# A change to a kernel

A Trainium2 kernel in raw Bass. Each change is traced through the code before it is run; then its result is given, and at the end why.

## The inputs

From the reference program:

~~~python
kernel_name = 'mk_adj_resnorm_d4_adj_r2_9172c1'
~~~

The reference program's inputs, by name, type and shape:

~~~text
x: float32 [4096, 128]
adj: float32 [4096, 4096]
L0_gnn_kernel: float32 [128, 128]
L0_gnn_bias: float32 [128]
L0_gnn_beta: float32 [4096]
L1_gnn_W1: float32 [128, 20]
L1_gnn_b1: float32 [20]
L1_gnn_W2: float32 [20, 20]
L1_gnn_b2: float32 [20]
L1_gnn_W3: float32 [20, 128]
L1_gnn_b3: float32 [128]
L2_gnn_W: float32 [128, 128]
L2_gnn_b: float32 [128]
L3_gnn_W_l: float32 [128, 128]
L3_gnn_W_r: float32 [128, 128]
L3_gnn_W_h: float32 [128, 128]
L3_gnn_W_g: float32 [128, 128]
L3_gnn_gamma: float32 [1]
~~~

## The kernel

This version passes the check below. Parts that the changes do not touch are left out, as marked.

~~~python
from contextlib import ExitStack
import numpy as np
import concourse.bass as bass
from concourse import mybir
F32 = mybir.dt.float32
F32R = mybir.dt.float32r
ALU = mybir.AluOpType
ACT = mybir.ActivationFunctionType
AX_X = mybir.AxisListType.X
P = 128
N = 4096
D = 128
H = 20
NB = N // P
CB = 4
CW = CB * P
NC = NB // CB
GB = 2
NG = NB // GB
RB = 4
NS = NG - RB // GB
# ... lines 22 to 32 stand in the diff
HL = 4
XP = 4
EPS = 1e-5
LAST_HALF = (2, 3)
SQRT_GUARD = 1e-8
QB = 2
QW = QB * P
NQ = NB // QB
NSTEP = NB // 2
# ... lines 42 to 48 stand in the diff
    "vw": (3,), "xfin": (5,), "mm1": range(6), "rr": (0,), "mm2": (1, 2), "tx": (0, 3), "mu": (0, 3),
}
def done(stage, s, c):
    return c + (1 + NC * sum(q < s for q in STAGES[stage]))
def build(nc, adj_s, adj_r, x_dram, beta_in, ident_in, comb_in, w, out):
    with ExitStack() as ctx:
        def sb(name, shape, dt=F32, on=ctx):
            return on.enter_context(nc.sbuf_tensor(name, shape, dt))
        def bank(name):
            return ctx.enter_context(nc.psum_tensor(name, [P, CW], F32))
# ... lines 59 to 65 stand in the diff
        w3 = sb("w3", [2 * H, D])
        w_l2 = sb("w_l2", [P, D])
        w_q, w_k, w_h, w_g = (sb(n, [P, D]) for n in ("w_q", "w_k", "w_h", "w_g"))
        bias0 = sb("bias0", [P, D])
        bias3, bias_l2 = sb("bias3", [1, D]), sb("bias_l2", [1, D])
        b1, b2 = sb("b1", [H, 1]), sb("b2", [H, 1])
# ... lines 72 to 78 stand in the diff
        ve, std, rstd, nmr = (sb(n, [P, CB]) for n in ("ve", "std", "rstd", "nmr"))
        mv_all = sb("mv_all", [P, NB * 2])
        x = sb("x", [P, NB * D])
        v = sb("v", [P, NB * D])
        st_hi = sb("st_hi", [P, NB * D], F32R)
        with ExitStack() as narrow:
            kept_part = sb("kept_part", [P, NC * CW], F32, narrow)
        st_lo = sb("st_lo", [P, NB * D], F32R)
        with ExitStack() as swp:
            resident = sb("resident", [P, NC * RW], F32, swp)
            raw = sb("raw", [P, RAW, TW], F32, swp)
            t_hi = sb("t_hi", [P, HL, TW], F32R, swp)
            t_lo = sb("t_lo", [P, HL, TW], F32R, swp)
            at = sb("at", [P, CW], F32, swp)
            xt = sb("xt", [P, CW], F32, swp)
            xb = sb("xb", [P, CW], F32, swp)
            xs = sb("xs", [P, CW], F32, swp)
            xn = sb("xn", [P, CW], F32, swp)
            bx = sb("bx", [P, CW], F32, swp)
            rsum = sb("rsum", [P, TW], F32, swp)
        with ExitStack() as att:
# ... lines 100 to 109 left out
            mx = [sb(f"mx{i}", [P, QB * NC], F32, att) for i in range(2)]
# ... lines 111 to 116 left out
            ve_a, std_a, rstd_a, nmr_a = (sb(n, [P, NB], F32, att) for n in ("ve_a", "std_a", "rstd_a", "nmr_a"))
        acc = [bank("acc0"), bank("acc1")]
        rs = [bank("rs0"), bank("rs1")]
        e0, e1, e2, e3 = (bank(f"e{i}") for i in range(4))
        def sem(name):
            return ctx.enter_context(nc.semaphore(name))
        past_wait = sem("past_wait")
        const_in, memset_done, out_done = sem("const_in"), sem("memset_done"), sem("out_done")
        x_in = [sem(f"x_in{i}") for i in range(XP)]
        raw_in = [sem(f"raw_in{i}") for i in range(RAW)]
        res_in = sem("res_in")
        hi_done, lo_done, pe_tile, pe_acc, sum_done = sem("hi_done"), sem("lo_done"), sem("pe_tile"), sem("pe_acc"), sem("sum_done")
        st_hi_done, st_lo_done = sem("st_hi_done"), sem("st_lo_done")
        kept_done = sem("kept_done")
        S = {k: sem(f"s_{k}") for k in STAGES}
        (k_mm, k_hi_done, k_lo_done, q_mm, q_hi_done, q_lo_done, s_mm, s_copied, max_done, negmax,
         exped, t_mm, ph_done, pl_done, pv_mm, bt_done, oh_mm, ct_done, og_mm, lsum_done, lrec_done,
         lg_done, o1_done, o2_done, sa_done, ga_done, mva_done, fin_ve, fin_std, fin_rc, fin_nmr,
         fin_x, fin_xa) = (sem(n) for n in (
# ... lines 136 to 138 left out
        def cols(t, c, width=CW):
            return t[:, c * width:(c + 1) * width] if isinstance(c, int) else t[:, bass.ds(c * width, width)]
        def blocks(ap, n=CB):
            return ap.rearrange("p (b f) -> p b f", b=n)
        def spread(ap, n=CB, width=D):
            return ap.unsqueeze(2).broadcast_to([P, n, width])
        def over_blocks(ap, n=CB):
            return ap.unsqueeze(1).broadcast_to([P, n, D])
        def chunks(eng, step):
            for s in range(NSWEEP):
                step(s, 0, 0)
                step(s, 1, 1)
                with eng.Fori(0, (NC - 2) // 2) as i:
                    step(s, i * 2 + 2, 0)
                    step(s, i * 2 + 3, 1)
        def tile_blocks(s, g):
            return GB - 1 if s in LAST_HALF and g == NS - 1 else GB
        def first(c):
            return isinstance(c, int) and c == 0
        def before(s, c):
            return (s - 1, NC - 1) if first(c) else (s, c - 1)
        def tile_no(s, c, g):
            return c * NS + (NC * NS * s + g)
        def landed(s, c, g):
            per = (NS - 1 - g % RAW) // RAW + 1
            return c * (16 * per) + 16 * (per * NC * s + g // RAW + 1)
        def wait_slot(sp, s, c, g):
            if g >= RAW:
                qs, qc, qg = s, c, g - RAW
# ... lines 168 to 178 stand in the diff
            return t[:, g * GB * D:(g + 1) * GB * D]
        def block_of(t, b):
            return t[:, b * D:(b + 1) * D]
        def pairs(eng, pair):
            pair(0, 0, True, False)
            pair(1, 1, False, False)
            with eng.Fori(0, (NQ - 4) // 2) as i:
# ... lines 186 to 192 left out
        LN_PARTS = ((0, NB - 2 * QB), (NB - 2 * QB, NB))
# ... lines 194 to 205 left out
                  (gamma, w["L3_gnn_gamma"].partition_broadcast(P)), (beta, beta_in)]
        n_const = 16 * len(consts)
        def kept_block(c):
            return cols(kept_part, c)
        def alone(eng):
            eng.sem_inc(past_wait, 1)
        def source(s):
            return x if s in (0, 5) else v
        def wait_source(eng, s, g):
            if s == 0:
                eng.wait_ge(x_in[g * XP // NG], 16)
            elif s in (1, 2, 3):
                eng.wait_ge(S["uw"], done("uw", s - 1, g * GB // CB))
            elif s == 4:
                eng.wait_ge(S["vw"], done("vw", 3, g * GB // CB))
            else:
                eng.wait_ge(S["xw"], done("xw", 4, g * GB // CB))
        block = ctx.enter_context(nc.Block())
        @block.sync
        def _(sp):
            def tile(c, g):
                return rows(adj_s, c * NS + g)
            def rows(t, n):
                return t[n] if isinstance(n, int) else t[bass.ds(n, 1)].rearrange("a p n -> (a p) n")
            def step(s, c, par):
                for g in range(NS):
                    if s == 0 and first(c):
                        if g % 2 == 0 and g < 2 * XP:
                            part = g // 2
                            sp.dma_start(cols(x, part, NB * D // XP),
                                         cols(x_dram, part, NB * D // XP)).then_inc(x_in[part], 16)
                        if g == 6:
                            for dst, src in consts:
                                sp.dma_start(dst[:, :], src).then_inc(const_in, 16)
                    if s == 0 and g == (7 if first(c) else 0):
                        if not first(c):
                            sp.wait_ge(res_in, c * 16)
                        sp.dma_start(cols(resident, c, RW), rows(adj_r, c)).then_inc(res_in, 16)
                    if not (s == 0 and first(c) and g < RAW):
                        wait_slot(sp, s, c, g)
                    n = tile_blocks(s, g) * CW
                    sp.dma_start(raw[:, g % RAW, :n], tile(c, g)[:, :n]).then_inc(raw_in[g % RAW], 16)
            chunks(sp, step)
            for n, (a, b, by_act) in enumerate(RESULT):
                if by_act:
                    sp.wait_ge(fin_xa, sum(r[2] for r in RESULT[:n]) + 1)
                else:
                    sp.wait_ge(fin_x, sum(not r[2] for r in RESULT[:n]) + 1)
                sp.dma_start(out[:, a * D:b * D], v[:, a * D:b * D]).then_inc(out_done, 16)
            sp.wait_ge(out_done, 16 * len(RESULT))
        @block.gpsimd
        def _(pool):
            nc.gpsimd.memset(v[:], 0.0).then_inc(memset_done, 1)
            pool.wait_ge(const_in, n_const)
            for part in x_in:
                pool.wait_ge(part, 16)
            def keep_old_x(s, c):
                if s == 5:
                    if first(c):
                        pool.wait_ge(S["resid"], done("resid", 4, NC - 1))
                    else:
                        pool.wait_ge(S["xfin"], done("xfin", 5, c) - 1)
                        pool.wait_ge(S["mm1"], done("mm1", 5, c) - 1)
                    pool.wait_ge(S["xw"], done("xw", 4, NC - 1))
                else:
                    if not (s == 0 and first(c)):
                        pool.wait_ge(S["resid"], done("resid", s, c) - 1)
                        pool.wait_ge(S["xw"], done("xw", s, c) - 1)
                alone(pool)
                if s == 0:
                    nc.gpsimd.tensor_tensor(blocks(xb[:, :]), blocks(cols(x, c)), over_blocks(bias0[:, :]),
                                            ALU.add).then_inc(S["xb"], 1)
                else:
                    nc.gpsimd.tensor_copy(xb[:, :], cols(x, c)).then_inc(S["xb"], 1)
            def step(s, c, par):
                has_before = not (s == 0 and first(c))
                ps, pc = before(s, c)
                if has_before and ps in STAGES["xb"]:
                    keep_old_x(ps, pc)
                if s == 0:
                    if not first(c):
                        pool.wait_ge(pe_acc, c)
                        alone(pool)
                    nc.gpsimd.tensor_tensor(blocks(bx[:, :]), blocks(cols(x, c)), spread(cols(beta, c, CB)),
                                            ALU.mult).then_inc(S["bx"], 1)
                if has_before and ps in STAGES["xw"]:
                    pool.wait_ge(S["norm"], done("norm", ps, pc))
                    alone(pool)
                    nc.gpsimd.tensor_copy(cols(x, pc), xn[:, :]).then_inc(S["xw"], 1)
            chunks(pool, step)
            keep_old_x(5, NC - 1)
# ... lines 297 to 303 stand in the diff
            def evacuate(s, c, par):
                act.wait_ge(pe_acc, c + (NC * s + 1))
                if not (s == 0 and first(c)):
# ... lines 307 to 314 stand in the diff
                    nc.scalar.activation(sq[:, :], e1[:, 0:CB], ACT.Sqrt).then_inc(S["sq"], 1)
                elif s in (1, 2):
                    act.wait_ge(S["mm1"], done("mm1", s, c))
                    nc.scalar.activation(xt[0:H, :], e2[0:H, :], ACT.Relu,
                                         bias=(b1 if s == 1 else b2)[:, 0:1]).then_inc(S["h1"], 1)
                elif s == 5:
                    act.wait_ge(S["mm1"], done("mm1", s, c))
                    nc.scalar.activation(cols(v, c), e2[:, :], ACT.Copy).then_inc(S["ht"], 1)
# ... lines 323 to 326 left out
            def normalise(s, c):
                if s in STAGES["norm"]:
                    act.wait_ge(S["rstd"], done("rstd", s, c))
                    if not (s == 0 and first(c)):
                        act.wait_ge(S["xw"], done("xw", s, c) - 1)
                    for b in range(CB):
                        i = nc.scalar.activation(block_of(xn, b), block_of(xs, b), ACT.Identity,
                                                 bias=nmr[:, b:b + 1], scale=rstd[:, b:b + 1])
                    i.then_inc(S["norm"], 1)
            def transposed(s, c):
                if s in STAGES["xt"]:
                    act.wait_ge(S["tx"], done("tx", s, c))
                    if not (s == 0 and first(c)):
                        act.wait_ge(S["mu"], done("mu", s, c) - 1)
                    nc.scalar.activation(xt[:, :], e2[:, :], ACT.Copy).then_inc(S["xt"], 1)
            def next_h(s, c):
                if s in STAGES["uw"]:
                    if s == 0:
                        act.wait_ge(S["mu"], done("mu", s, c))
                        if first(c):
# ... lines 347 to 349 left out
                    nc.scalar.activation(blocks(cols(v, c))[:, :, 0:H],
                                         e3[:, 0:CB * H].rearrange("p (b h) -> p b h", b=CB),
                                         ACT.Copy).then_inc(S["uw"], 1)
            def step(s, c, par):
# ... lines 354 to 367 stand in the diff
                        if g == 2:
                            evacuate(ps, pc, 1 - par)
                        if g == 4:
                            second(ps, pc)
                        if g == 8:
                            deviation(ps, pc)
                        if g == 10:
                            normalise(ps, pc)
                        if g == 12:
                            transposed(ps, pc)
                if has_before:
                    next_h(ps, pc)
            chunks(act, step)
            for g in range(NS, NG):
                stationary_hi(5, g)
            evacuate(5, NC - 1, 1)
            second(5, NC - 1)
            def keys_hi(c):
                act.wait_ge(k_mm, c + 1)
                nc.scalar.activation(cols(k_hi, c), (acc[0], e3)[c % 2][:, :], ACT.Copy).then_inc(k_hi_done, 1)
            def query_hi(q, par):
                act.wait_ge(q_mm, q + 1)
                nc.scalar.activation(q_hi[:, par, :], e0[:, QW:2 * QW], ACT.Copy).then_inc(q_hi_done, 1)
            def exponent(q, par, j, rb):
                if j == 0 and rb == 0 and not (isinstance(q, int) and q < 2):
# ... lines 393 to 395 left out
                part = pb[par][:, rb, j * EW:(j + 1) * EW]
                nc.scalar.activation(part, part, ACT.Exp, bias=nm[par][:, rb:rb + 1],
                                     accum_out=ls[par][:, rb * EQ + j:rb * EQ + j + 1]).then_inc(exped, 1)
            def pair(q, par, is_first, is_last):
                for k in range(NSTEP):
# ... lines 401 to 403 left out
                    nc.scalar.activation(p_hi[:, k % 2, :], (e2, e3)[k % 2][:, :], ACT.Copy).then_inc(ph_done, 1)
# ... lines 405 to 412 left out
                    if not is_first and k == 3:
                        act.wait_ge(pv_mm, q * NSTEP)
                        if not (isinstance(q, int) and q < 2):
                            act.wait_ge(oh_mm, q - 1)
                        nc.scalar.activation(bt[:, :], acc[1 - par][:, 0:QW], ACT.Copy).then_inc(bt_done, 1)
                    if not is_first and k == 7:
                        act.wait_ge(oh_mm, q)
                        nc.scalar.activation(ct[:, :], e0[:, 0:QW], ACT.Copy).then_inc(ct_done, 1)
                    if not is_last and k == 11 and not (isinstance(q, int) and q + 2 >= NQ):
                        query_hi(q + 2, par)
            def last_deviation(part):
                a, b = LN_PARTS[part]
                act.wait_ge(fin_ve, part + 1)
                nc.scalar.activation(std_a[:, a:b], ve_a[:, a:b], ACT.Sqrt).then_inc(fin_std, 1)
            def last_norm(k):
                a, b = ACT_LN[k]
                act.wait_ge(fin_nmr, 1)
                for n in range(a, b):
                    i = nc.scalar.activation(block_of(v, n), block_of(x, n), ACT.Identity,
# ... lines 432 to 434 left out
            for c in range(NC):
# ... lines 436 to 443 left out
            nc.scalar.activation(bt[:, :], acc[1][:, 0:QW], ACT.Copy).then_inc(bt_done, 1)
            act.wait_ge(oh_mm, NQ)
            nc.scalar.activation(ct[:, :], e0[:, 0:QW], ACT.Copy).then_inc(ct_done, 1)
            last_deviation(1)
# ... lines 448 to 469 stand in the diff
                nc.vector.tensor_tensor(rsum[:, 0:CW], rsum[:, 0:CW], rsum[:, CW:2 * CW],
                                        ALU.add).then_inc(S["rr"], 1)
            def stationary_lo(s, g, n):
                dve.wait_ge(st_hi_done, n + 1)
                if s in NARROW:
                    hi, src = blocks(group(st_hi, g)), blocks(group(v, g))
                    nc.vector.tensor_tensor(hi[:, :, H:2 * H], src[:, :, 0:H], hi[:, :, 0:H].bitcast(F32),
                                            ALU.subtract).then_inc(st_lo_done, 1)
                else:
                    nc.vector.tensor_tensor(group(st_lo, g), group(source(s), g), group(st_hi, g).bitcast(F32),
                                            ALU.subtract).then_inc(st_lo_done, 1)
            def degrees(s, c):
                if first(c):
                    dve.wait_ge(const_in, n_const)
                dve.wait_ge(S["sq"], done("sq", s, c))
                nc.vector.tensor_tensor(deg[:, :], e1[:, 0:CB], cols(beta, c, CB), ALU.add).then_inc(S["deg"], 1)
                nc.vector.tensor_scalar(dg2[:, :], sq[:, :], SQRT_GUARD, None, ALU.add).then_inc(S["dg2"], 1)
# ... lines 487 to 489 left out
                nc.vector.reciprocal(cols(dinv, c, CB), dg2[:, :]).then_inc(S["dinv0"], 1)
            def residual_1(s, c):
                if s in STAGES["resid"]:
                    dve.wait_ge(S["mm1"], done("mm1", s, c))
                    if not (s == 0 and first(c)):
# ... lines 495 to 500 left out
                    elif s == 3:
                        dve.wait_ge(S["xb"], done("xb", s, c))
                        nc.vector.scalar_tensor_tensor(out=xs[:, :], in0=e0[:, :], scalar=0.0, in1=xb[:, :],
# ... lines 504 to 507 left out
            def residual_2(s, c):
                if s in STAGES["resid"]:
                    dve.wait_ge(S["t1"], done("t1", s, c))
                    if s == 3:
                        nc.vector.scalar_tensor_tensor(out=xs[:, :], in0=xs[:, :], scalar=0.0, in1=xb[:, :],
                                                       op0=ALU.max, op1=ALU.add).then_inc(S["resid"], 1)
                    else:
                        dve.wait_ge(S["xb"], done("xb", s, c))
                        nc.vector.tensor_tensor(xs[:, :], xs[:, :], xb[:, :], ALU.add).then_inc(S["resid"], 1)
                elif s == 5:
                    dve.wait_ge(S["mm1"], done("mm1", s, c))
                    dve.wait_ge(S["xb"], done("xb", s, c))
                    nc.vector.tensor_tensor(cols(x, c), e0[:, :], xb[:, :], ALU.add).then_inc(S["xfin"], 1)
            def statistics(s, c):
                if s in STAGES["bst"]:
                    dve.wait_ge(S["resid"], done("resid", s, c))
                    for b in range(CB):
                        i = nc.vector.bn_stats(stats[:, b, :], block_of(xs, b))
# ... lines 526 to 540 left out
            def laplacian_h(c):
                dve.wait_ge(S["mu"], done("mu", 3, c))
                nc.vector.tensor_tensor(blocks(cols(v, c)), blocks(e3[:, :]), spread(cols(dinv, c, CB)),
                                        ALU.mult).then_inc(S["vw"], 1)
            def step(s, c, par):
# ... lines 546 to 561 stand in the diff
                        if s == 4 and first(c):
                            laplacian_h(NC - 2)
                    if has_before:
                        if g == 4:
                            residual_1(ps, pc)
                        if g == 5:
                            residual_2(ps, pc)
                        if g == 6:
                            statistics(ps, pc)
# ... lines 571 to 583 stand in the diff
                nc.vector.tensor_tensor(cols(k_lo, c), (acc[0], e3)[c % 2][:, :], cols(k_hi, c).bitcast(F32),
                                        ALU.subtract).then_inc(k_lo_done, 1)
            def query_lo(q, par):
                dve.wait_ge(q_hi_done, q + 1)
                nc.vector.tensor_tensor(q_lo[:, par, :], e0[:, QW:2 * QW], q_hi[:, par, :].bitcast(F32),
                                        ALU.subtract).then_inc(q_lo_done, 1)
            def scores(q, par, u):
                rb, j = divmod(u, NC)
                dve.wait_ge(s_mm, q * (QB * NC) + (u + 1))
                nc.vector.tensor_scalar(pb[par][:, rb, j * CW:(j + 1) * CW], rs[u % 2][:, :], 1.0, None, ALU.mult,
                                        ALU.max, accum_out=mx[par][:, u:u + 1]).then_inc(s_copied, 1)
                if j == NC - 1:
                    dve.wait_ge(s_copied, q * (QB * NC) + (u + 1))
                    nc.vector.reduce_max(mxr[:, rb:rb + 1], mx[par][:, rb * NC:(rb + 1) * NC],
# ... lines 598 to 609 left out
            def finish_add(q):
                dve.wait_ge(lg_done, q + 1)
                dve.wait_ge(og_mm, q + 1)
                nc.vector.tensor_tensor(blocks(o_s[:, :], QB), blocks(e1[:, 0:QW], QB), spread(lg[:, :], QB),
                                        ALU.mult).then_inc(o1_done, 1)
                dve.wait_ge(o1_done, q + 1)
                nc.vector.tensor_tensor(cols(x, q, QW), o_s[:, :], cols(x, q, QW), ALU.add).then_inc(o2_done, 1)
            def finish_stats(q):
# ... lines 618 to 627 left out
                nc.vector.tensor_copy(cols(mv_all, q, 2 * QB), mv_a[:, :, :].rearrange("p b t -> p (b t)")).then_inc(
                    mva_done, 1)
            def pair(q, par, is_first, is_last):
                for k in range(NSTEP):
                    dve.wait_ge(ph_done, q * NSTEP + (k + 1))
                    nc.vector.tensor_tensor(p_lo[:, k % 2, :], (e2, e3)[k % 2][:, :],
                                            p_hi[:, k % 2, :].bitcast(F32), ALU.subtract).then_inc(pl_done, 1)
# ... lines 635 to 649 left out
                    if not is_last and k == 11 and not (isinstance(q, int) and q + 2 >= NQ):
                        query_lo(q + 2, par)
            mva = mv_all[:, :].rearrange("p (b t) -> p b t", t=2)
            def last_variance(part):
                a, b = LN_PARTS[part]
                dve.wait_ge(mva_done, b // QB)
                nc.vector.tensor_scalar(ve_a[:, a:b], mva[:, a:b, 1], EPS, None, ALU.add).then_inc(fin_ve, 1)
            def last_scales(part):
                a, b = LN_PARTS[part]
                dve.wait_ge(fin_std, part + 1)
                nc.vector.reciprocal(rstd_a[:, a:b], std_a[:, a:b]).then_inc(fin_rc, 1)
                dve.wait_ge(fin_rc, part + 1)
                nc.vector.scalar_tensor_tensor(out=nmr_a[:, a:b], in0=mva[:, a:b, 0], scalar=-1.0,
                                               in1=rstd_a[:, a:b], op0=ALU.mult, op1=ALU.mult).then_inc(fin_nmr, 1)
                dve.wait_ge(fin_nmr, part + 1)
            def last_norm(a, b):
                for n in range(a, b):
                    i = nc.vector.tensor_scalar(block_of(v, n), block_of(x, n), rstd_a[:, n:n + 1],
# ... lines 668 to 670 left out
            for c in range(NC):
# ... lines 672 to 676 left out
            for u in range(NC - 3, QB * NC):
# ... lines 678 to 680 left out
            finish_add(NQ - 1)
            finish_stats(NQ - 1)
            last_variance(1)
            last_scales(1)
# ... lines 685 to 701 stand in the diff
                    for b in range(CB):
                        mm(e0[:, b * D:(b + 1) * D], ones_f[0:1, :], bias3[:, :], start=True, stop=False)
                        i = mm(e0[:, b * D:(b + 1) * D], at[0:2 * H, b * P:(b + 1) * P], w3[:, :],
                               start=False, stop=True)
                else:
                    if s == 4:
                        pe.wait_ge(S["t1"], done("t1", 4, c) - 1)
                    elif first(c):
                        pe.wait_ge(S["t1"], done("t1", 4, NC - 1))
                    else:
                        pe.wait_ge(S["xfin"], done("xfin", 5, c) - 1)
                    for b in range(CB):
                        i = mm(e0[:, b * D:(b + 1) * D], block_of(at, b), ident[:, :], is_transpose=True,
                               start=True, stop=True)
                    if s == 5:
                        if not first(c):
                            pe.wait_ge(S["ht"], done("ht", 5, c) - 1)
                        pe.wait_ge(S["xb"], done("xb", 5, c))
                        for b in range(CB):
                            i = mm(e2[:, b * D:(b + 1) * D], block_of(xb, b), ident[:, :], is_transpose=True,
                                   start=True, stop=True)
                i.then_inc(S["mm1"], 1)
            def epilogue_2(s, c):
                if s in (1, 2):
                    pe.wait_ge(S["h1"], done("h1", s, c))
                    pe.wait_ge(S["uw"], done("uw", s, c) - 1)
                    for b in range(CB):
                        i = mm(e3[:, b * H:(b + 1) * H], xt[0:H, b * P:(b + 1) * P],
                               w2[:, :] if s == 1 else ident[0:H, 0:H], start=True, stop=True)
                    i.then_inc(S["mm2"], 1)
            def epilogue_3(s, c):
                if s in (0, 3):
                    pe.wait_ge(S["norm"], done("norm", s, c))
                    for b in range(CB):
                        i = mm(e2[:, b * D:(b + 1) * D], block_of(xn, b), ident[:, :], is_transpose=True,
                               start=True, stop=True)
                    i.then_inc(S["tx"], 1)
            def epilogue_4(s, c):
                if s in (0, 3):
                    pe.wait_ge(S["xt"], done("xt", s, c))
                    if s == 0 and not first(c):
                        pe.wait_ge(S["uw"], done("uw", 0, c) - 1)
                    if s == 3:
                        if first(c):
                            pe.wait_ge(S["uw"], done("uw", 2, NC - 1))
                        else:
                            pe.wait_ge(S["vw"], done("vw", 3, c) - 1)
                    wide, rhs = (H, w1) if s == 0 else (D, w_l2)
                    for b in range(CB):
                        if s == 3:
                            mm(e3[:, b * D:(b + 1) * D], ones_f[0:1, :], bias_l2[:, :], start=True, stop=False)
                        i = mm(e3[:, b * wide:(b + 1) * wide], block_of(xt, b), rhs[:, :], start=(s == 0), stop=True)
                    i.then_inc(S["mu"], 1)
# ... lines 755 to 784 stand in the diff
                            epilogue_1(ps, pc, 1 - par)
                        if g == 5:
                            epilogue_2(ps, pc)
                        if g == 9:
                            epilogue_3(ps, pc)
                        if g == 11:
                            epilogue_4(ps, pc)
                    if s == 0 and g == 4:
                        if first(c):
                            pe.wait_ge(const_in, n_const)
# ... lines 795 to 803 stand in the diff
                        kept = range(RB)
                        wait_source(pe, s, NG - 1)
                    else:
                        kept = []
                    if tile_blocks(s, g) < GB:
                        if s == LAST_HALF[0]:
                            pe.wait_ge(kept_done, c + 1)
                        mm(a[:, :], block_of(st_hi, NS * GB - 1).bitcast(F32), kept_block(c), start=False, stop=False)
                    if s == 0 and len(kept) and kept[0] == 0:
                        pe.wait_ge(res_in, c * 16 + 16)
                    for j in kept:
                        i = mm(a[:, :], block_of(source(s), NS * GB + j), cols(resident, c * RB + j),
                               start=False, stop=(j == RB - 1))
                    if g == NS - 1:
                        i.then_inc(pe_acc, 1)
            chunks(pe, step)
            def keys(c):
                pe.wait_ge(S["ht"], done("ht", 5, c))
                if c == 0:
                    pe.wait_ge(S["at"], done("at", 5, NC - 2))
                elif c > 1:
                    pe.wait_ge(k_lo_done, c - 1)
                mm((acc[0], e3)[c % 2][:, :], w_k[:, :], cols(v, c), start=True, stop=True).then_inc(k_mm, 1)
            def query(q):
                if isinstance(q, int) and q == 0:
                    pe.wait_ge(S["xfin"], done("xfin", 5, NC - 1))
                elif isinstance(q, int) and q == 1:
                    pe.wait_ge(q_lo_done, 1)
                elif not (isinstance(q, int) and q == 2):
                    pe.wait_ge(ct_done, q - 2)
                mm(e0[:, QW:2 * QW], w_q[:, :], cols(v, q, QW), start=True, stop=True).then_inc(q_mm, 1)
            def scores(q, par, u):
                rb, j = divmod(u, NC)
                if u == 0:
                    pe.wait_ge(q_lo_done, q + 1)
                if not (isinstance(q, int) and q == 0 and u < 2):
                    pe.wait_ge(s_copied, q * (QB * NC) + (u - 1))
# ... lines 841 to 846 left out
                mm(rs[u % 2][:, :], ql, kh, start=False, stop=True).then_inc(s_mm, 1)
# ... lines 848 to 859 left out
            def out_h(q):
                pe.wait_ge(bt_done, q + 1)
                mm(e0[:, 0:QW], w_h[:, :], bt[:, :], start=True, stop=True).then_inc(oh_mm, 1)
# ... lines 863 to 869 left out
            def pair(q, par, is_first, is_last):
                for k in range(NSTEP):
# ... lines 872 to 876 left out
                    for u in range(2):
                        for rb in range(QB):
                            col = (2 * k + u) * P
                            i = mm(e[:, u * QW + rb * P:u * QW + (rb + 1) * P], pb[par][:, rb, col:col + P],
# ... lines 881 to 893 left out
                    if not is_last and k == 10 and not (isinstance(q, int) and q + 2 >= NQ):
                        query(q + 2)
            for c in range(NC):
                keys(c)
                if c == 1:
                    epilogue_1(5, NC - 1, 1)
                if c in (2, 4):
                    query(c // 2 - 1)
                if c > 2:
# ... lines 903 to 909 stand in the diff
            out_g(NQ - 1)
INPUTS = ["beta", "L0_gnn_kernel", "L0_gnn_bias", "L1_gnn_W1", "L1_gnn_b1", "L1_gnn_W2", "L1_gnn_b2", "L1_gnn_W3",
          "L1_gnn_b3", "L2_gnn_W", "L2_gnn_b", "L3_gnn_W_l", "L3_gnn_W_r", "L3_gnn_W_h", "L3_gnn_W_g",
          "L3_gnn_gamma"]
def kernel(**inputs):
# ... lines 915 to 917 left out
    adj = np.asarray(inputs["adj"]).reshape(P, NC, CB, P, NB)
    streamed = adj[..., :NS * GB].reshape(P, NC, CB, P, NS, GB).transpose(1, 4, 3, 5, 2, 0)
    kept = adj[..., NS * GB:].transpose(1, 3, 4, 2, 0)
    arrays = {
        "adj_s": np.ascontiguousarray(streamed).reshape(NC * NS, P, TW),
        "adj_r": np.ascontiguousarray(kept).reshape(NC, P, RW),
        "x": np.ascontiguousarray(inputs["x"]).reshape(P, NB * D),
        "beta": np.ascontiguousarray(inputs["L0_gnn_beta"]).reshape(P, NB),
# ... lines 926 to 931 left out
    out = nc.dram_tensor("out", (P, NB * D), F32, kind="ExternalOutput").ap()
    build(nc, aps["adj_s"], aps["adj_r"], aps["x"], aps["beta"], aps["ident"], aps["comb"], aps, out)
    r = run_bass_kernel_spmd(nc, [{f"in_{k}": a for k, a in arrays.items()}], core_ids=[0])
    return np.asarray(r.results[0]["out"]).reshape(N, D)
~~~

## The check

Each version is built for the chip and then run in the instruction-level simulator with its race detector on. The run must end, and the outputs must be finite and agree with the reference within bounds. A version can fail by a data race, a semaphore race, a deadlock, NaN or inf, wrong values, a read of memory that it has not written, or a refusal by the build. The simulator fills memory that was never written with NaN and refuses most reads of bytes that still belong to an earlier tile.

## Change 1, to the kernel above

~~~diff
--- before.py
+++ after.py
@@ -22,11 +22,7 @@
 TW = GB * CW
 NSWEEP = 6
 NARROW = (1, 2, 3)
-FIRST_SUMMED = 0
-ADDS = ((1, 1), (2, 2), (3, 3), (6, "res0"), (8, 8), (9, 9), (10, 10), (11, 11), (12, "res1"))
-SUMMED = (FIRST_SUMMED,) + tuple(t for _, t in ADDS if isinstance(t, int))
-NSUM = len(ADDS)
-FIRST_ONES = min(g for g in range(NS) if g not in SUMMED)
+NSUM = NS - 1 + RB // GB
 KEPT_AFTER = (3, 6, 9, NS - 1)
 RW = RB * CW
 RAW = 8
@@ -42,7 +38,7 @@
 EQ = 4
 EW = N // EQ
 STAGES = {
-    "xb": (0, 3, 4, 5), "bx": (0,), "xw": (0, 3, 4), "at": range(6), "rs": (0,), "sq": (0,),
+    "xb": (0, 3, 4, 5), "bx": (0,), "xw": (0, 3, 4), "at": range(6), "sq": (0,),
     "h1": (1, 2), "dinv0": (0,), "deg": (0,), "inv": (0,), "dg2": (0,), "t1": (0, 3, 4),
     "resid": (0, 3, 4), "bst": (0, 3, 4), "agg": (0, 3, 4), "var": (0, 3, 4), "std": (0, 3, 4),
     "rc": (0, 3, 4), "rstd": (0, 3, 4), "norm": (0, 3, 4), "xt": (0, 3), "ht": (5,), "uw": (0, 1, 2),
@@ -59,7 +55,6 @@
         ident = sb("ident", [P, P])
         comb = sb("comb", [2 * H, P])
         ones_f = sb("ones_f", [P, P])
-        ones_r = sb("ones_r", [P, P], F32R)
         k0 = sb("k0", [P, D])
         w1 = sb("w1", [P, H])
         w2 = sb("w2", [H, H])
@@ -72,7 +67,6 @@
         gamma = sb("gamma", [P, 1])
         beta = sb("beta", [P, NB])
         dinv = sb("dinv", [P, NB])
-        rs_row = sb("rs_row", [1, CW])
         sq, deg, inv, dg2 = (sb(n, [P, CB]) for n in ("sq", "deg", "inv", "dg2"))
         stats = sb("stats", [P, CB, 6])
         mv = sb("mv", [P, CB, 2])
@@ -168,11 +162,11 @@
             else:
                 qs, qc = before(s, c)
                 qg = g + (NS - 1 - g) // RAW * RAW
-            if qs == 0 and qg in SUMMED:
-                n = [t for _, t in ADDS].index(qg or ADDS[0][1])
-                sp.wait_ge(sum_done, qc * NSUM + (n + 1))
+            if qs == 0:
+                sp.wait_ge(sum_done, qc * NSUM + max(qg, 1))
+                sp.wait_ge(pe_tile, tile_no(0, qc, qg) + 1)
             else:
-                sp.wait_ge(lo_done, tile_no(qs, qc, qg) + 1)
+                sp.wait_ge(lo_done, tile_no(qs - 1, qc, qg) + 1)
                 if qs == LAST_HALF[0] - 1 and qg == NS - 1:
                     sp.wait_ge(kept_done, qc + 1)
         def group(t, g):
@@ -297,7 +291,7 @@
         @block.scalar
         def _(act):
             def stationary_hi(s, g):
-                if s > 0 and g < NS:
+                if s > 1 and g < NS:
                     act.wait_ge(pe_tile, tile_no(s - 1, NC - 1, g) + 1)
                 wait_source(act, s, g)
                 nc.scalar.activation(group(st_hi, g), group(source(s), g), ACT.Copy).then_inc(st_hi_done, 1)
@@ -307,8 +301,6 @@
                     act.wait_ge(S["mm1"], done("mm1", s, c) - 1)
                 rows = slice(0, 2 * H if s in NARROW else P)
                 nc.scalar.activation(at[rows, :], acc[par][rows, :], ACT.Copy).then_inc(S["at"], 1)
-                if s == 0:
-                    nc.scalar.activation(rs_row[:, :], rs[par][0:1, :], ACT.Copy).then_inc(S["rs"], 1)
             def second(s, c):
                 if s == 0:
                     act.wait_ge(S["mm1"], done("mm1", s, c))
@@ -354,14 +346,15 @@
                 has_before = not (s == 0 and first(c))
                 ps, pc = before(s, c)
                 for g in range(NS):
-                    if first(c):
-                        stationary_hi(s, g)
-                    act.wait_ge(raw_in[g % RAW], landed(s, c, g))
-                    if not (s == 0 and first(c) and g < HL):
-                        act.wait_ge(pe_tile, tile_no(s, c, g) - (HL - 1))
-                    n = tile_blocks(s, g) * CW
-                    nc.scalar.activation(t_hi[:, (par * NS + g) % HL, :n], raw[:, g % RAW, :n],
-                                         ACT.Copy).then_inc(hi_done, 1)
+                    if s > 0:
+                        if first(c):
+                            stationary_hi(s, g)
+                        act.wait_ge(raw_in[g % RAW], landed(s, c, g))
+                        if not (s == 1 and first(c) and g < HL):
+                            act.wait_ge(pe_tile, tile_no(s, c, g) - (HL - 1))
+                        n = tile_blocks(s, g) * CW
+                        nc.scalar.activation(t_hi[:, (par * NS + g) % HL, :n], raw[:, g % RAW, :n],
+                                             ACT.Copy).then_inc(hi_done, 1)
                     if s == LAST_HALF[0] - 1 and g == NS - 1:
                         nc.scalar.activation(kept_block(c), raw[:, g % RAW, CW:], ACT.Copy).then_inc(kept_done, 1)
                     if has_before:
@@ -448,22 +441,23 @@
         @block.vector
         def _(dve):
             nc.vector.memset(ones_f[:, :], 1.0).then_inc(memset_done, 1)
-            nc.vector.memset(ones_r[:, :].bitcast(F32), 1.0).then_inc(memset_done, 1)
             def row_sum(c, n):
+                if n < NS - 1:
+                    dve.wait_ge(raw_in[(n + 1) % RAW], landed(0, c, n + 1))
                 if n == 0:
+                    dve.wait_ge(raw_in[0], landed(0, c, 0))
                     if not first(c):
                         dve.wait_ge(S["rr"], done("rr", 0, c) - 1)
-                        dve.wait_ge(pe_acc, c)
+                        dve.wait_ge(S["mm1"], done("mm1", 0, c) - 1)
                     nc.vector.tensor_tensor(rsum[:, :], raw[:, 0, :], raw[:, 1, :], ALU.add).then_inc(sum_done, 1)
                 else:
                     dve.wait_ge(sum_done, c * NSUM + n)
-                    tile = ADDS[n][1]
-                    if isinstance(tile, int):
-                        other = raw[:, tile % RAW, :]
+                    if n < NS - 1:
+                        other = raw[:, (n + 1) % RAW, :]
                     else:
-                        if tile == "res0":
+                        if n == NS - 1:
                             dve.wait_ge(res_in, c * 16 + 16)
-                        other = cols(resident, c * (RB // GB) + int(tile[3]), TW)
+                        other = cols(resident, c * (RB // GB) + (n - NS + 1), TW)
                     nc.vector.tensor_tensor(rsum[:, :], rsum[:, :], other, ALU.add).then_inc(sum_done, 1)
             def fold(c):
                 dve.wait_ge(sum_done, c * NSUM + NSUM)
@@ -546,16 +540,17 @@
                 has_before = not (s == 0 and first(c))
                 ps, pc = before(s, c)
                 for g in range(NS):
-                    if first(c):
-                        stationary_lo(s, g, NS * s + g)
-                    dve.wait_ge(hi_done, tile_no(s, c, g) + 1)
-                    n = tile_blocks(s, g) * CW
-                    nc.vector.tensor_tensor(t_lo[:, (par * NS + g) % HL, :n], raw[:, g % RAW, :n],
-                                            t_hi[:, (par * NS + g) % HL, :n].bitcast(F32),
-                                            ALU.subtract).then_inc(lo_done, 1)
-                    for n, (after, _) in enumerate(ADDS):
-                        if s == 0 and after == g:
-                            row_sum(c, n)
+                    if s == 0:
+                        if g > 0:
+                            row_sum(c, g - 1)
+                    else:
+                        if first(c):
+                            stationary_lo(s, g, NS * (s - 1) + g)
+                        dve.wait_ge(hi_done, tile_no(s - 1, c, g) + 1)
+                        n = tile_blocks(s, g) * CW
+                        nc.vector.tensor_tensor(t_lo[:, (par * NS + g) % HL, :n], raw[:, g % RAW, :n],
+                                                t_hi[:, (par * NS + g) % HL, :n].bitcast(F32),
+                                                ALU.subtract).then_inc(lo_done, 1)
                     if g == 1:
                         if s == 3 and not (isinstance(c, int) and c < 2):
                             laplacian_h(c - 2)
@@ -571,13 +566,15 @@
                         if g == 8:
                             scales(ps, pc)
                 if s == 0:
+                    for n in range(NS - 1, NSUM):
+                        row_sum(c, n)
                     fold(c)
                 if s == 4 and first(c):
                     laplacian_h(NC - 1)
             chunks(dve, step)
             for g in range(NS, NG):
-                stationary_lo(5, g, NSWEEP * NS + g - NS)
-            dve.wait_ge(st_lo_done, NSWEEP * NS + NG - NS)
+                stationary_lo(5, g, NS * (NSWEEP - 1) + g - NS)
+            dve.wait_ge(st_lo_done, NS * (NSWEEP - 1) + NG - NS)
             residual_2(5, NC - 1)
             def keys_lo(c):
                 dve.wait_ge(k_hi_done, c + 1)
@@ -685,17 +682,16 @@
             last_norm(*LN_PARTS[1])
         @block.tensor
         def _(pe):
-            pe.wait_ge(memset_done, 3)
+            pe.wait_ge(memset_done, 2)
             mm = nc.tensor.matmul
             def epilogue_1(s, c, par):
                 pe.wait_ge(S["at"], done("at", s, c))
                 if s == 0:
-                    pe.wait_ge(S["rs"], done("rs", s, c))
+                    pe.wait_ge(S["rr"], done("rr", 0, c))
                     for b in range(CB):
                         mm(e0[:, b * D:(b + 1) * D], block_of(at, b), k0[:, :], start=True, stop=True)
                     for b in range(CB):
-                        i = mm(e1[:, b:b + 1], rs_row[0:1, b * P:(b + 1) * P], ones_f[0:1, 0:1],
-                               start=True, stop=True)
+                        i = mm(e1[:, b:b + 1], block_of(rsum, b), ones_f[:, 0:1], start=True, stop=True)
                 elif s in (1, 2):
                     i = mm(e2[:, :], comb[:, :], at[0:2 * H, :], start=True, stop=True)
                 elif s == 3:
@@ -755,30 +751,31 @@
             def step(s, c, par):
                 has_before = not (s == 0 and first(c))
                 ps, pc = before(s, c)
-                a, r = acc[par], rs[par]
+                a = acc[par]
                 if not (s == 0 and isinstance(c, int) and c < 2):
                     pe.wait_ge(S["at"], done("at", s, c) - 2)
+                for g in range(NS):
                     if s == 0:
-                        pe.wait_ge(S["rs"], done("rs", s, c) - 2)
-                for g in range(NS):
-                    hi, lo = t_hi[:, (par * NS + g) % HL, :], t_lo[:, (par * NS + g) % HL, :]
-                    ones_too = s == 0 and g not in SUMMED
-                    if first(c):
-                        pe.wait_ge(st_lo_done, NS * s + g + 1)
-                    pe.wait_ge(hi_done, tile_no(s, c, g) + 1)
-                    for j in range(tile_blocks(s, g)):
-                        b, m = g * GB + j, slice(j * CW, (j + 1) * CW)
-                        mm(a[:, :], block_of(st_hi, b), hi[:, m], start=(b == 0), stop=False)
-                        if s not in NARROW:
-                            mm(a[:, :], block_of(st_lo, b), hi[:, m], start=False, stop=False)
-                        if ones_too:
-                            mm(r[:, :], ones_r[:, :], hi[:, m], start=(g == FIRST_ONES and j == 0), stop=False)
-                    pe.wait_ge(lo_done, tile_no(s, c, g) + 1)
-                    for j in range(tile_blocks(s, g)):
-                        b, m = g * GB + j, slice(j * CW, (j + 1) * CW)
-                        if ones_too:
-                            mm(r[:, :], ones_r[:, :], lo[:, m], start=False, stop=False)
-                        i = mm(a[:, :], block_of(st_hi, b), lo[:, m], start=False, stop=False)
+                        if first(c):
+                            pe.wait_ge(x_in[g * XP // NG], 16)
+                        pe.wait_ge(raw_in[g % RAW], landed(s, c, g))
+                        for j in range(GB):
+                            i = mm(a[:, :], block_of(x, g * GB + j), raw[:, g % RAW, j * CW:(j + 1) * CW],
+                                   start=(g == 0 and j == 0), stop=False)
+                    else:
+                        hi, lo = t_hi[:, (par * NS + g) % HL, :], t_lo[:, (par * NS + g) % HL, :]
+                        if first(c):
+                            pe.wait_ge(st_lo_done, NS * (s - 1) + g + 1)
+                        pe.wait_ge(hi_done, tile_no(s - 1, c, g) + 1)
+                        for j in range(tile_blocks(s, g)):
+                            b, m = g * GB + j, slice(j * CW, (j + 1) * CW)
+                            mm(a[:, :], block_of(st_hi, b), hi[:, m], start=(b == 0), stop=False)
+                            if s not in NARROW:
+                                mm(a[:, :], block_of(st_lo, b), hi[:, m], start=False, stop=False)
+                        pe.wait_ge(lo_done, tile_no(s - 1, c, g) + 1)
+                        for j in range(tile_blocks(s, g)):
+                            b, m = g * GB + j, slice(j * CW, (j + 1) * CW)
+                            i = mm(a[:, :], block_of(st_hi, b), lo[:, m], start=False, stop=False)
                     i.then_inc(pe_tile, 1)
                     if has_before:
                         if g == 1:
@@ -795,9 +792,6 @@
                         pe.wait_ge(S["bx"], done("bx", 0, c))
                         for b in range(CB):
                             mm(a[:, b * D:(b + 1) * D], block_of(bx, b), ident[:, :], start=False, stop=False)
-                    if s == 0 and g == NS - 1:
-                        pe.wait_ge(S["rr"], done("rr", 0, c))
-                        mm(r[:, :], ones_f[:, :], rsum[:, 0:CW], start=False, stop=True)
                     if g in KEPT_AFTER and not first(c):
                         kept = [KEPT_AFTER.index(g)]
                     elif g == NS - 1:
@@ -903,7 +897,7 @@
                     scores(0, 0, c - 3)
             for u in range(NC - 3, QB * NC):
                 scores(0, 0, u)
-            pe.wait_ge(st_lo_done, NSWEEP * NS + NG - NS)
+            pe.wait_ge(st_lo_done, NS * (NSWEEP - 1) + NG - NS)
             pairs(pe, pair)
             weighted(NQ - 1, 1, NSTEP - 1)
             out_h(NQ - 1)
~~~

### Trace

1. The hunks, in order.
- Constants: FIRST_SUMMED, ADDS, SUMMED and FIRST_ONES go; NSUM = NS - 1 + RB // GB.
- STAGES loses "rs"; SBUF loses `ones_r` and `rs_row`.
- `wait_slot`: sweep 0 slots are released by `sum_done` and `pe_tile`, later ones by `lo_done` at `tile_no(qs - 1, ...)`.
- ACT: `stationary_hi` waits for `pe_tile` only for s > 1; `evacuate` drops the `rs_row` copy; the `t_hi` work runs only for s > 0.
- DVE: one memset fewer; `row_sum` covers all 14 tiles and both resident halves; `t_lo` and `stationary_lo` run only for s > 0; `st_lo_done` counts are rebased.
- PE: the memset count becomes 2; `epilogue_1(0)` multiplies `rsum` by `ones_f` into e1; sweep 0 multiplies `block_of(x, ...)` by `raw` directly; the `rs` banks leave the sweeps.

2. Constants: NB=32, NC=8, NG=16, NS=14, RAW=8, HL=4, so NSUM = 13+2 = 15. `row_sum(c, 0)` adds tiles 0 and 1, n=1..12 adds tiles 2..13, n=13,14 add resident halves 0 and 1. DVE calls n=0..12 at g=1..13 and n=13,14 before `fold(c)`. Every tile is added once, 15 increments per chunk.

3. Is a raw slot refilled too early? Tile qg≥1 is consumed at `sum_done` = qc*15+qg; tile 0 at +1, which is `max(qg, 1)`. PE's read is covered by `pe_tile` at `tile_no(0, qc, qg) + 1`. For chunk 1, g=0 maps to qg=8, g=5 to 13, g=6 to 6, g=7 to 7. Both readers are waited for. `landed(0,c,0)` is c*32+16 and `landed(0,c,8)` is c*32+32, each refill following both consumers, so no wait can be met by the wrong DMA.

4. Rebased counters. `hi_done` and `lo_done` first rise in sweep 1, and readers use `tile_no(s - 1, c, g) + 1`, which gives 1 at s=1, c=0, g=0. `pe_tile` still counts sweep 0, so ACT's `tile_no(s, c, g) - (HL - 1)` covers the tile four earlier; slots run g%4 for par 0 and (g+2)%4 for par 1. The first four `t_hi` slots of sweep 1 have no earlier user. `st_lo_done` totals 14*5+2 = 72 at the end, matching `NS * (NSWEEP - 1) + NG - NS`.

5. `memset_done` has one DVE and one Pool increment, and PE waits for 2. The lines following `if first(c):` in `next_h` are left out, so whether another threshold on it exists cannot be read. The verdict does not use it.

6. Row sums. `mm(e1[:, b:b + 1], block_of(rsum, b), ones_f[:, 0:1])` has K=128, M=128, N=1; the Trainium skill gives a matmul as lhsT.T @ rhs, so e1 receives the sum over partitions of each folded column. That equals the former quantity. Both operands are F32 in SBUF. `rr` is waited for first, and `row_sum(c, 0)` waits for `mm1` of chunk c-1 before overwriting `rsum`.

7. Does that last wait close a cycle? PE reaches `epilogue_1(0, c-1)` at g=1 of chunk c, after tiles 0 and 1. Those refills need tiles 8 and 9 of chunk c-1, summed before `fold(c-1)`. It also needs `at` (ACT, from `pe_acc`) and `rr` (c-1). None needs `row_sum(c, 0)`. No cycle here.

8. The new operand `block_of(x, g * GB + j)`: who writes x during sweep 0? Formerly PE streamed against `st_hi`/`st_lo`, copies of x taken while c=0. Only kept blocks 28..31 were read from x itself. Now every chunk reads blocks 0..27 of x. The loads are waited for through `x_in` at c=0, so first contents are present.

9. Pool also writes x in this sweep: `STAGES["xw"]` is (0, 3, 4), and `nc.gpsimd.tensor_copy(cols(x, pc), xn[:, :]).then_inc(S["xw"], 1)` runs in Pool's step c with pc=c-1. In step (0,1) it overwrites x columns 0..511, blocks 0..3, with normalised values of chunk 0. PE reads those blocks at g=0 and g=1 of every later chunk.

10. Chunk 1: does the write come after PE's reads of blocks 0..3? Pool waits for `norm` of chunk 0, which descends from `mm1` of chunk 0. PE issues that after tiles 0 and 1 of chunk 1, and the Trainium skill states that matmuls start and complete in program order. Chunk 1's reads are therefore older than the write.

11. Chunk 2, g=0: PE waits for `S["at"]` at done("at",0,2)-2 = 1 and for `raw_in[0]` at landed(0,2,0) = 80, then reads blocks 0 and 1. Could either carry the `xw` of chunk 0? The `at` value 1 is older than `norm`. The DMA waits for `sum_done` and `pe_tile` of chunk 1 tile 8; DVE's sums wait for DMA landings, `rr` and `mm1`, none of which follows this copy.

12. Other PE waits during chunk 1: `bx`(1) at g=4 is incremented before `xw`(0) in Pool's step; `norm`(0) at g=9 precedes the copy; `xt`(0) at g=11 is ACT's. The waiters on `xw` printed for this sweep are `normalise(0, 1)` on ACT and `keep_old_x` on Pool, both feeding later work. The first PE wait that could follow the copy is `bx`(2), at g=4 of chunk 2. So PE's read of blocks 0 and 1 at g=0 and of 2 and 3 at g=1 has no order with Pool's write. This is a data race in SBUF.

13. If timing places the copy first, chunk 2 multiplies adjacency by normalised x in blocks 0..3 rather than by the original x, and later chunks lose more blocks. Values would be wrong even without the race. At chunk 3, `bx`(2) lies between, so blocks 0..3 are ordered there but hold the replaced data.

14. Remaining places. `st_lo` shares bytes with `kept_part`, yet is now written only from sweep 4, after the kept reads of sweeps 2 and 3; dropping its sweep 0 use only lessens that overlap. `rs` banks are left to attention alone. Removed SBUF tensors only free space.

15. Ranking: the unordered read of x at sweep 0, chunk 2, tile 0 against Pool's `xw` of chunk 0 comes first and holds on every schedule, since no semaphore chain joins them. Wrong values follow from the same overwriting. With the race detector on, the forecast is a data race.

Verdict before the run: it fails with a data race (chance of passing: 3 in 100).

### Result

The version failed with a data race.

~~~text
RaceCondition: Single-core race (core 0)
READ(x) without proper synchronization with prior op WRITE(x) which is Pool instruction #10, but this READ is only synchronized with Pool instructions through #9.
Prior Instruction I-2285 :  PL TensorCopy out=[dt.float32@x_set:[[4096, 128], [1, 512]]] in=[dt.float32@xn_set:[[512, 128], [1, 512]]]  update:S[s_xw]++1
Current Instruction I-7735 :  PE Matmult wait:S[raw_in0]>=R[PE_tmp_7732] out=[dt.float32@acc0_set:[[512, 128], [1, 512]]] in=[dt.float32@raw_set:[[8192, 128], [1, 512]], dt.float32@x_set:[[4096, 128], [1, 128]]] start_tensor_calc=True stop_tensor_calc=False tile_size=(128, 128) tile_position=(0, 0) 
~~~

## Trying a fix

Steps 8, 9 and 12 found this. I-7735, PE's matmul with the `x` operand into `acc0`, knows Pool only through #9; I-2285, Pool's copy of `xn` into `x`, is #10. Sweep 0 needs an unmodified copy of `x`; the F32 tensor `kept_part` is idle until sweep 1.

~~~diff
--- before.py
+++ after.py
@@ -118,4 +118,5 @@
         const_in, memset_done, out_done = sem("const_in"), sem("memset_done"), sem("out_done")
         x_in = [sem(f"x_in{i}") for i in range(XP)]
+        x_old_in = [sem(f"x_old_in{i}") for i in range(XP)]
         raw_in = [sem(f"raw_in{i}") for i in range(RAW)]
         res_in = sem("res_in")
@@ -229,4 +230,6 @@
                             sp.dma_start(cols(x, part, NB * D // XP),
                                          cols(x_dram, part, NB * D // XP)).then_inc(x_in[part], 16)
+                            sp.dma_start(cols(kept_part, part, NB * D // XP),
+                                         cols(x_dram, part, NB * D // XP)).then_inc(x_old_in[part], 16)
                         if g == 6:
                             for dst, src in consts:
@@ -758,8 +761,8 @@
                     if s == 0:
                         if first(c):
-                            pe.wait_ge(x_in[g * XP // NG], 16)
+                            pe.wait_ge(x_old_in[g * XP // NG], 16)
                         pe.wait_ge(raw_in[g % RAW], landed(s, c, g))
                         for j in range(GB):
-                            i = mm(a[:, :], block_of(x, g * GB + j), raw[:, g % RAW, j * CW:(j + 1) * CW],
+                            i = mm(a[:, :], block_of(kept_part, g * GB + j), raw[:, g % RAW, j * CW:(j + 1) * CW],
                                    start=(g == 0 and j == 0), stop=False)
                     else:
~~~

`kept_part` has 4096 columns, as `x` has, and costs no space. ACT first rewrites it at g=13 of sweep 1, after waiting for `pe_acc` 8 at g=2, so every sweep 0 read is older. Blocks 28 to 31 stay in `x` and are overwritten only after chunk 7. Four new semaphores fit. The main risk is a left-out `memset_done` threshold of 3 in `next_h`, which would now deadlock. Chance of passing: 77 in 100.

The patched version passed the check.

The pass confirms that the fault is gone, and that the left-out `memset_done` threshold feared in the forecast, a guess, causes no deadlock; the patched version was not run on a chip. It cures the fault: the streamed reads and Pool's write share no bytes, and the direct F32 product stays. It costs four semaphores and a second load of `x`, whose blocks 28 to 31 go unread in the copy.

## Why change 1 failed

A buffer that one engine updates in place can give another engine its old values for a whole sweep only if each read is ordered before the update, or if the read takes bytes that the update leaves alone. Before the change, PE streamed `st_hi`/`st_lo`, filled while c=0, and read only blocks 28..31 from x.

A chip would compute wrong values too. The Trainium skill's architecture page calls unsynced concurrent access to the same memory a real hazard, and by the code chunk 3 reads replaced data even where ordered.

The trace in hindsight. Steps 8 to 12 decided it, and they hold. Recounting gives 15 increments per chunk, `raw_in[0]` at 80, `at` at 1, 72 for `st_lo_done` and blocks 0..3 in the first copy; all agree. Step 5 met left-out lines and did not build on them. The first result settles that a copy by Pool is unordered with the read; the chunk numbers remain likely. The wrong values of step 13 were not seen in a run of their own. The patched version lacks them, because the streamed blocks of sweep 0 come from `kept_part`, which Pool never writes, and ACT first rewrites it in sweep 1, after its wait for the last `pe_acc` of sweep 0.

To carry over. When a change swaps a copied matmul operand for its source buffer, check whether another engine updates that source in place during the same sweep, and follow the waits between each later read and that write. A read that needs the old values must be ordered before the write; one ordered after it is no race but gets the new values.
